# A change to a kernel

A Trainium2 kernel in raw Bass. Each change is traced through the code before it is run; then its result is given, and at the end why.

## The inputs

The reference program's inputs, by name, type and shape:

~~~text
x: float32 [2, 1024, 256]
ctx_1024: float32 [2, 77, 256]
mask_Bx1xS2_if1: int32 [2, 1, 77]
L0_attn_w_attn: float32 [256, 768]
L0_attn_b_attn: float32 [768]
L0_attn_w_proj: float32 [256, 256]
L0_attn_b_proj: float32 [256]
L0_xattn_Wq: float32 [256, 256]
L0_xattn_bq: float32 [256]
L0_xattn_Wk: float32 [256, 256]
L0_xattn_bk: float32 [256]
L0_xattn_Wv: float32 [256, 256]
L0_xattn_bv: float32 [256]
L0_xattn_Wo: float32 [256, 256]
L0_xattn_bo: float32 [256]
L0_ffn_centroids: float32 [8, 256]
L0_ffn_ln_g: float32 [8, 256]
L0_ffn_ln_b: float32 [8, 256]
L0_ffn_w1: float32 [8, 1024, 256]
L0_ffn_b1: float32 [8, 1024]
L0_ffn_w2: float32 [8, 256, 1024]
L0_ffn_b2: float32 [8, 256]
L1_attn_W_qkv: float32 [256, 3072]
L1_attn_b_qkv: float32 [3072]
L1_attn_W_out: float32 [1024, 256]
L1_attn_b_out: float32 [256]
L1_xattn_w_q: float32 [256, 256]
L1_xattn_b_q: float32 [256]
L1_xattn_w_k: float32 [256, 256]
L1_xattn_b_k: float32 [256]
L1_xattn_w_v: float32 [256, 256]
L1_xattn_b_v: float32 [256]
L1_xattn_w_o: float32 [256, 256]
L1_xattn_b_o: float32 [256]
L1_ffn_ln1_w: float32 [256]
L1_ffn_ln2_w: float32 [256]
L1_ffn_wq: float32 [256, 256]
L1_ffn_wk: float32 [256, 256]
L1_ffn_wv: float32 [256, 256]
L1_ffn_wo: float32 [256, 256]
L1_ffn_gate_w: float32 [8, 256]
L1_ffn_w1: float32 [8, 512, 256]
L1_ffn_w2: float32 [8, 256, 512]
L1_ffn_w3: float32 [8, 512, 256]
~~~

## The kernel

This version passes the check below. Parts that the changes do not touch are left out, as marked.

~~~python
import numpy as np
import concourse.bass as bass
from concourse import mybir
from contextlib import ExitStack
F32 = mybir.dt.float32
BF16 = mybir.dt.bfloat16
I32 = mybir.dt.int32
ALU = mybir.AluOpType
ACT = mybir.ActivationFunctionType
AX = mybir.AxisListType
B, S, D = 2, 1024, 256
T = B * S
P = 128
NT = T // P
KD = D // P
C = 256
NC = T // C
CT = C // P
SC = 77
HEADS = 16
E = 8
R = 256
NEG = -1.0e30
MASKED = -4.0e9
EPS = 1e-5
def two_halves(eng, n, step):
    step((0, 0, 0), None)
    step((1, 1, 0), (0, 0, 0))
    with eng.Fori(0, n // 2 - 1) as i:
        step((2 * i + 2, 0, i + 1), (2 * i + 1, 1, i))
        step((2 * i + 3, 1, i + 1), (2 * i + 2, 0, i + 1))
    step(None, (n - 1, 1, n // 2 - 1))
def in_stages(eng, n, step):
    step((0, 0, 0), None, None)
    step((1, 1, 0), (0, 0, 0), None)
    step((2, 0, 1), (1, 1, 0), (0, 0, 0))
    with eng.Fori(0, n // 2 - 2) as i:
        step((2 * i + 3, 1, i + 1), (2 * i + 2, 0, i + 1), (2 * i + 1, 1, i))
        step((2 * i + 4, 0, i + 2), (2 * i + 3, 1, i + 1), (2 * i + 2, 0, i + 1))
    step((n - 1, 1, n // 2 - 1), (n - 2, 0, n // 2 - 1), (n - 3, 1, n // 2 - 2))
    step(None, (n - 1, 1, n // 2 - 1), (n - 2, 0, n // 2 - 1))
    step(None, None, (n - 1, 1, n // 2 - 1))
def in_thirds(eng, n, step):
    assert (n - 2) % 3 == 0
    step((0, 0, 0), None)
    step((1, 1, 0), (0, 0, 0))
    with eng.Fori(0, (n - 2) // 3) as i:
        step((3 * i + 2, 2, i), (3 * i + 1, 1, i))
        step((3 * i + 3, 0, i + 1), (3 * i + 2, 2, i))
        step((3 * i + 4, 1, i + 1), (3 * i + 3, 0, i + 1))
    step(None, (n - 1, 1, (n - 2) // 3))
def wait(eng, sem, value):
    if not isinstance(value, int) or value > 0:
        eng.wait_ge(sem, value)
class Stage:
    def __init__(self, nc, name):
        self.nc, self.name, self.ctx, self.sems = nc, name, ExitStack(), []
    def __enter__(self):
        return self
    def __exit__(self, *_):
        if self.sems:
            self.nc.clear_and_free_semaphores(self.sems)
            self.nc.all_engine_barrier()
        self.ctx.close()
    def sb(self, name, shape, dt=F32):
        return self.ctx.enter_context(self.nc.sbuf_tensor(f"{self.name}_{name}", shape, dt))
    def ps(self, name, shape, dt=F32):
        return self.ctx.enter_context(self.nc.psum_tensor(f"{self.name}_{name}", shape, dt))
    def sem(self, name):
        self.sems.append(self.nc.alloc_semaphore(name=f"{self.name}_{name}"))
        return self.sems[-1]
    def block(self):
        return self.nc.Block()
def setup_stage(nc, G, x):
    with Stage(nc, "init") as st:
        filled, shaped, loaded, done = st.sem("filled"), st.sem("shaped"), st.sem("loaded"), st.sem("done")
        mS = st.sb("maskS", [P, P])
        mT = st.sb("maskT", [P, P])
        with st.block() as block:
            @block.sync
            def _(sp):
                sp.dma_start(G["X"][:], x.rearrange("(t p) d -> p t d", p=P)).then_inc(loaded, 16)
                sp.wait_ge(loaded, 16)
            @block.gpsimd
            def _(pool):
                for t in (G["ident"], mS, mT, G["sel16"], G["sel64"]):
                    pool.memset(t[:], 0.0).then_inc(filled, 1)
                pool.memset(G["eps"][:], EPS)
                pool.memset(G["lower"][:], 1.0).then_inc(filled, 1)
                pool.memset(G["ones"][:], 1.0)
                pool.wait_ge(filled, 6)
                def select(t, view, pattern, base, mult, op, fill):
                    pool.affine_select(out=view, in_=view, compare_op=op, fill=fill, base=base,
                                       pattern=pattern, channel_multiplier=mult).then_inc(shaped, 1)
                select(None, G["ident"][:], [[-1, P]], 0, 1, ALU.not_equal, 1.0)
                select(None, mS[:], [[-1, P]], 0, 1, ALU.is_ge, NEG)
                select(None, mT[:], [[1, P]], 0, -1, ALU.is_ge, NEG)
                select(None, G["sel16"][:].rearrange("p (a r) -> p a r", r=32), [[-32, 4], [0, 32]], -16, 1,
                       ALU.not_equal, 1.0)
                select(None, G["sel64"][:], [[0, 64]], -64, 1, ALU.not_equal, 1.0)
                select(None, G["lower"][:], [[1, P]], 0, -1, ALU.is_gt, 0.0)
            @block.vector
            def _(dve):
                dve.wait_ge(shaped, 6)
                dve.tensor_copy(G["identb"][:], G["ident"][:])
                dve.tensor_copy(G["maskS"][:], mS[:])
                dve.tensor_copy(G["maskT"][:], mT[:]).then_inc(done, 1)
def token_stage(nc, G, tag, *, norm, attn=None, resid=None, units=(), rope=False, wide=None,
                wf=None, bf=None, fscale=None, wv=None, bv=None, heads_group=4, hd=16, outs=None, gate=None,
                ln2=None):
    kf = attn[1].shape[0] // P if attn else 0
    narrow = attn is not None and len(attn[0].shape) == 4
    n_units = len(units)
    n_rot = n_units if rope else 0
    v_cols = wv.shape[1] if wv is not None else 0
    v_parts = max(1, v_cols // 512)
    n_rows_units = CT * v_parts if wv is not None else (CT if gate is not None else 0)
    NU = n_units + n_rot + n_rows_units
    SETS = [list(range(s, min(s + 4, n_units))) for s in range(0, n_units, 4)]
    NS = len(SETS)
    USET = len(SETS[0]) if SETS else 0
    RP = 4 if NU >= 4 else 2
    assert 2 * NU % RP == 0 and (NS <= 1 or NS % 2 == 0)
    passes = 1 if norm in ("ln", "rms") else 2
    dve_frees = [u >= n_units + n_rot or rope for u in range(NU)]
    with Stage(nc, tag) as st:
        if attn:
            ot = [st.sb(f"attnT{p}", [P, kf, C]) for p in range(2)]
            wo = st.sb("wo", [P, kf, D])
            bo = st.sb("bo", [P, CT, D])
        nf = wf.shape[1] if wf is not None else 0
        wfs = st.sb("wf", [P, KD, nf]) if nf else None
        bfs = st.sb("bf", [P, nf // P]) if bf is not None else None
        fsc = st.sb("fscale", [P, KD]) if fscale is not None else None
        wvs = st.sb("wv", [P, KD, v_cols]) if wv is not None else None
        bvs = st.sb("bv", [P, v_cols]) if bv is not None else None
        wg = st.sb("wg", [P, KD, E]) if gate is not None else None
        ln2s = st.sb("ln2", [P, CT, D]) if ln2 is not None else None
        if rope:
            cos = st.sb("cos", [P, T])
            sin = st.sb("sin", [P, T])
            t1 = st.sb("t1", [P, 4, C])
            t2 = st.sb("t2", [P, 4, C])
        xn = [st.sb(f"xn{p}", [P, CT, D]) for p in range(2)]
        xT = [st.sb(f"xT{p}", [P, KD, C]) for p in range(2)]
        stats = st.sb("stats", [P, CT, 6])
        mv = st.sb("mv", [P, CT, 2])
        ms = st.sb("ms", [P, CT, 2])
        sd = st.sb("sd", [P, CT, 1])
        rs = st.sb("rs", [P, CT, 1])
        if NS:
            fo = [st.sb(f"f{p}", [P, USET, C]) for p in range(2)]
        if NS and wide is None:
            rr = [st.sb(f"r{p}", [P, USET, C]) for p in range(2)]
            parts = [st.sb(f"parts{p}", [P, USET, 3, C], BF16) for p in range(2)]
        HPG = v_cols // hd if wv is not None else 0
        if HPG:
            vst = [st.sb(f"v{p}", [P, CT, HPG, hd + 1]) for p in range(2)]
        psY = [st.ps(f"psY{p}", [P, CT, D]) for p in range(2)]
        psX = [st.ps(f"psX{p}", [P, CT, KD, P]) for p in range(2)]
        psP = [st.ps(f"psP{p}", [P, 512]) for p in range(RP)]
        w_ld, o_ld = st.sem("weights_loaded"), [st.sem(f"attn_loaded{p}") for p in range(2)]
        y_ready, y_free = st.sem("y_ready"), st.sem("y_free")
        var_ready, sd_ready = st.sem("var_ready"), st.sem("sd_ready")
        xn_ready, turned, xT_ready = st.sem("xn_ready"), st.sem("turned"), st.sem("xT_ready")
        pu_ready, act_free, dve_free = st.sem("proj_ready"), st.sem("proj_free_act"), st.sem("proj_free_dve")
        parts_ready = st.sem("parts_ready")
        f_out = [st.sem(f"f_stored{p}") for p in range(2)]
        v_out = [st.sem(f"v_stored{p}") for p in range(2)]
        kept = st.sem("kept")
        loads = []
        if attn:
            loads += [(wo[:], attn[1].rearrange("(k p) n -> p k n", p=P))]
            if attn[2] is not None:
                loads += [(bo[:, t, :], attn[2].partition_broadcast(P)) for t in range(CT)]
        if nf:
            loads += [(wfs[:], wf.rearrange("(k p) n -> p k n", p=P))]
        if bf is not None:
            loads += [(bfs[:], bf)]
        if fscale is not None:
            loads += [(fsc[:], fscale)]
        if wv is not None:
# ... lines 183 to 192 left out
        def set_buffer(piece, s):
            c, p, r = piece
            return (p, r) if NS == 1 else (s % 2, c * (NS // 2) + s // 2)
# ... lines 196 to 235 left out
            def _(sp):
                for dst, src in loads:
                    sp.dma_start(dst, src).then_inc(w_ld, 16)
                def step(front, back):
                    if front and attn:
                        c, p, r = front
                        wait(sp, y_ready, c - 1)
                        if narrow:
                            view = attn[0].rearrange("(k e) o f t -> e k o f t", e=2)
                            for e in range(2):
                                sp.dma_start(ot[p][64 * e:64 * (e + 1), :, :],
                                             view[e, :, bass.ds(r, 1), :, C * p:C * (p + 1)].rearrange(
                                                 "k o f t -> f (k o) t")).then_inc(o_ld[p], 16)
                        else:
                            sp.dma_start(ot[p][:], attn[0][:, bass.ds(c * C, C)].rearrange("(k p) t -> p k t", p=P)
                                         ).then_inc(o_ld[p], 16)
                    if back and wide is not None:
                        store(sp, back)
                two_halves(sp, NC, step)
                if wide is not None:
                    all_stored(sp)
                sp.wait_ge(w_ld, n_loads)
            @block.gpsimd
            def _(pool):
                if outs is None and not NS or wide is not None:
                    return
                two_halves(pool, NC, lambda front, back: store(pool, back) if back else None)
                all_stored(pool)
# ... lines 264 to 326 left out
            def _(act):
                def step(front, back):
                    if front:
                        c, p, r = front
                        for q in range(passes):
                            act.wait_ge(var_ready, c * passes + q + 1)
                            src = mv[:, :, 1:2] if not (norm == "rms" or (norm == "ln_rms" and q)) else ms[:, :, 1:2]
                            act.activation(sd[:], src, ACT.Sqrt, bias=G["eps"][:]).then_inc(sd_ready, 1)
                    if back:
                        c, p, r = back
                        if isinstance(c, int) and c == 0:
                            act.wait_ge(w_ld, n_loads)
                        for s in range(NS):
                            b, uses = set_buffer(back, s)
                            us = SETS[s]
                            if not rope:
                                wait(act, f_out[b], uses * store_per_use)
                                for i, u in enumerate(us):
                                    act.wait_ge(pu_ready, c * NU + u + 1)
                                    slot = (p * NU + u) % RP
                                    bias = bfs[:, u:u + 1] if bf is not None else 0.0
                                    act.activation(fo[b][:, i, :], psP[slot][:, 0:C], ACT.Identity if bf is not None
                                                   else ACT.Copy, bias=bias).then_inc(act_free, 1)
                    if front:
                        c, p, r = front
                        act.wait_ge(turned, c + 1)
                        wait(act, pu_ready, (c - 1) * NU)
                        if fscale is None:
                            act.activation(xT[p][:].rearrange("p k (t q) -> p t k q", q=P), psX[p][:], ACT.Copy
                                           ).then_inc(xT_ready, 1)
                        else:
                            act.activation(xT[p][:, 0, :].rearrange("p (t q) -> p t q", q=P), psX[p][:, :, 0, :],
                                           ACT.Copy, scale=fsc[:, 0:1])
                            act.activation(xT[p][:, 1, :].rearrange("p (t q) -> p t q", q=P), psX[p][:, :, 1, :],
                                           ACT.Copy, scale=fsc[:, 1:2]).then_inc(xT_ready, 1)
                two_halves(act, NC, step)
# ... lines 363 to 482 left out
def context_stage(nc, G, tag, ctxT, wk, bk, wv, bv, mask, k_out, v_out, mask_out):
    W = B * SC
# ... lines 485 to 500 left out
            def _(sp):
                sp.dma_start(cT[:], ctxT.rearrange("(k p) t -> p k t", p=P)).then_inc(loaded, 16)
                sp.dma_start(wks[:], wk.rearrange("(k p) n -> p k n", p=P)).then_inc(loaded, 16)
                sp.dma_start(wvs[:], wv.rearrange("(k p) n -> p k n", p=P)).then_inc(loaded, 16)
                sp.dma_start(bks[:], bk).then_inc(loaded, 16)
                sp.dma_start(bvs[:], bv.partition_broadcast(SC)).then_inc(loaded, 16)
                if mask is not None:
                    sp.dma_start(mi[:], mask.rearrange("b a s -> (b a s)").partition_broadcast(P)).then_inc(loaded, 16)
                sp.wait_ge(done, 1)
                for hg in range(HEADS // 4):
                    at = hg % 2 * 64
                    for b in range(B):
                        sp.dma_start(k_out[:, hg, b].rearrange("i f s -> f i s"),
                                     parts[at:at + 64, hg // 2, :, b * SC:(b + 1) * SC]).then_inc(stored, 16)
                for b in range(B):
                    sp.dma_start(v_out[:, b].rearrange("g p x -> p g x"),
                                 v[:, b].rearrange("p (g h) x -> p g (h x)", h=4)).then_inc(stored, 16)
                if mask is not None:
                    for hg in range(HEADS // 4):
                        sp.dma_start(mask_out[hg * B:(hg + 1) * B].rearrange("(a b) h s -> a b h s", a=1), mb[:]
                                     ).then_inc(stored, 16)
                sp.wait_ge(stored, 16 * (HEADS // 4 * B + B + (HEADS // 4 if mask is not None else 0)))
            @block.tensor
            def _(pe):
                pe.wait_ge(loaded, 16 * (n - 1))
                for m in range(KD):
                    for k in range(KD):
                        pe.matmul(psK[m][:, 0:W], wks[:, k, m * P:(m + 1) * P], cT[:, k, :], start=(k == 0),
                                  stop=(k == KD - 1))
                for b in range(B):
                    for k in range(KD):
                        mm = pe.matmul(psV[b][0:SC, 0:D], cT[:, k, b * SC:(b + 1) * SC], wvs[:, k, :],
                                       start=(k == 0), stop=(k == KD - 1))
                mm.then_inc(ready, 1)
            @block.vector
            def _(dve):
                dve.memset(v[:, :, :, 16:17], 1.0)
                dve.wait_ge(loaded, 16 * (n - 1))
                if mask is not None:
                    dve.tensor_scalar(mf[:], mi[:], 0.0, None, ALU.not_equal)
                    dve.drain()
                    for b in range(B):
                        for h in range(4):
                            dve.tensor_scalar(mb[:, b, h, :], mf[0:1, b * SC:(b + 1) * SC], -MASKED, MASKED,
                                              ALU.mult, ALU.add)
                dve.wait_ge(ready, 1)
                for m in range(KD):
                    dve.tensor_scalar(f[:, m, :], psK[m][:, 0:W], bks[:, m:m + 1], None, ALU.add)
                    if mask is not None:
                        dve.drain()
                        dve.tensor_tensor(f[:, m, :], f[:, m, :], mf[:], ALU.mult)
                dve.drain()
                dve.tensor_copy(parts[:, :, 0, :], f[:])
                dve.drain()
                dve.tensor_tensor(r[:], f[:], parts[:, :, 0, :], ALU.subtract)
                dve.drain()
                dve.tensor_copy(parts[:, :, 1, :], r[:])
                dve.drain()
                dve.tensor_tensor(parts[:, :, 2, :], r[:], parts[:, :, 1, :], ALU.subtract)
                for b in range(B):
                    ins = dve.tensor_tensor(v[:, b, :, 0:16], psV[b][0:SC, 0:D].rearrange("p (h r) -> p h r", r=16),
                                            bvs[:].rearrange("p (h r) -> p h r", r=16), ALU.add)
                dve.drain()
                dve.memset(G["tick"][:], 0.0).then_inc(done, 1)
Q_PARTS = (0, 0, 1, 1, 0, 2)
K_PARTS = (0, 1, 0, 1, 2, 0)
def spread(costs_front, costs_back, first):
    work, total = np.cumsum(costs_back[first:]), sum(costs_front)
    done = np.cumsum(costs_front)
    return [0] * first + [int(np.searchsorted(done, w / work[-1] * total * (1 + 1e-9), side="right")) for w in work]
def attention_stage(nc, G, tag, *, q, k, v, o, causal=False, cross=False, mask=None, sums=None):
    H, hd = 4, 16
    n_groups = (HEADS // H) * B
    KT = [(0, SC)] if cross else [(i * P, P) for i in range(S // P)]
    NK = SC if cross else S
    QT = S // P
# ... lines 577 to 581 left out
    NS = len(units1)
    ugs = [(qh, i, max(0, k0 - 512 * qh) if causal else 0) for qh in range(2) for i, (k0, _) in enumerate(KT)
           if not causal or k0 < 512 * (qh + 1)]
    NUG, NST = len(ugs), len(ugs) * H
    HALF = [ug[0] for ug in ugs].index(1) * H
    RING = 3
    VC = H * (hd + 1)
    VT = 1 if cross else QT
    n_turns = 1 if cross else 2
    TR = H * QT // n_turns
    if not cross:
        due = spread([(t + 1) * P if causal else S for t, _ in units1],
                     [512 - ugs[u // H][2] for u in range(NST)], 0)
        INVERT_AT = NS // 2 if causal else NS // 4
    with Stage(nc, tag) as st:
# ... lines 597 to 625 left out
        stored = [st.sem(f"stored{p}") for p in range(3)]
        n_ld = 2 * len(Q_PARTS) + (mask is not None) + 1
        with st.block() as block:
            @block.sync
# ... lines 630 to 693 left out
            def _(pool):
                for p in (1, 2):
                    pool.memset(ks[p][base:K2], 1.0)
                    pool.drain()
                    if mask is not None:
                        pool.memset(qs[p][base:K2], 1.0)
                        pool.drain()
                if sums is not None:
                    pool.memset(rec[:], 0.0)
                    pool.drain()
                pool.memset(pool_tick[:], 0.0).then_inc(ones_set[1], 1)
                def step(front, back):
                    if back:
                        g, p, r = back
                        if sums is not None:
                            pool.wait_ge(inv_in, 16 * H * (g + 1))
                        else:
                            pool.wait_ge(rec_done, g + 1)
                        wait(pool, stored[p], r * H * 16)
                        pool.tensor_tensor(on[p][:], osb[p][:], rec[:], ALU.mult).then_inc(o_done, 1)
                        pool.wait_ge(o_done, g + 1)
                        for h in range(H):
                            pool.dma_start(o.rearrange("g o f t -> (g o) f t")[bass.ds(2 * g, 2), 16 * h:16 * h + 16]
                                           .rearrange("a f t -> f a t"),
                                           on[p][32 * h:32 * h + 16, :].rearrange("f (a t) -> f a t", a=2)
                                           ).then_inc(stored[p], 16)
                in_thirds(pool, n_groups, step)
                for p in range(3):
                    pool.wait_ge(stored[p], (n_groups - p + 2) // 3 * H * 16)
            @block.tensor
            def _(pe):
# ... lines 725 to 753 left out
                def rows_units(front, first, last):
                    for s in range(first, last):
                        rows_unit(front, s)
                        if n_turns == 2 and s == NS // 2:
                            turn_max(front, 0)
                def turn_max(front, w):
                    g = front[0]
                    pe.wait_ge(s_free, g * NS + (w + 1) * NS // n_turns)
                    part = (mx[:] if n_turns == 1 else mx[:, w:w + 1]).rearrange("p a h t -> p (a h t)")
                    pe.transpose(ps1[1][0:TR, 0:P], part, G["ident"][:]).then_inc(mt_ready, 1)
# ... lines 764 to 805 left out
                def step(front, back):
                    if front and (cross or not back):
                        pe.wait_ge(ld[front[1]], 16 * n_ld * (front[2] + 1))
                        rows_units(front, 0, NS)
                    if not back:
# ... lines 811 to 818 left out
                    for u in range(NST):
# ... lines 820 to 831 left out
                        if front and due[u] > s:
                            if s == 0:
                                pe.wait_ge(ld[front[1]], 16 * n_ld * (front[2] + 1))
                            rows_units(front, s, due[u])
                            s = due[u]
# ... lines 837 to 843 left out
            def _(act):
                def step(front, back):
                    if not back:
                        return
                    g, p, r = back
                    for u in range(NST):
                        ug, h = u // H, u % H
                        qh, i, c0 = ugs[ug]
                        rows = KT[i][1]
                        act.wait_ge(st_ready, g * NST + u + 1)
                        if h == 0 and ug >= RING:
                            act.wait_ge(pv_done, g * NUG + ug - RING + 1)
                        act.activation(pr[ug % RING][0:rows, h, c0:512], ps2[u % 2][0:rows, 0:512 - c0], ACT.Exp,
                                       scale=scale).then_inc(ex_done, 1)
                    act.wait_ge(pv_done, (g + 1) * NUG)
                    wait(act, o_done, g - 1)
                    act.activation(osb[p][:], psO[:], ACT.Copy).then_inc(o_copied, 1)
                in_thirds(act, n_groups, step)
# ... lines 862 to 921 left out
def wide_attention_stage(nc, G, tag, *, q, k, v, o):
    hd = 64
    n_groups = HEADS * B
    QT = S // P
    scale = float(hd) ** -0.5
    NS = QT
    NST = 2 * QT
    RING = 8
    NADD = NST - 2
    added_at = lambda u: u + 1 if u < 2 else u - 1
    FIRST_ROWS, LAST_ROWS = 5, 13
    due = [min(NS, max(0, -(-NS * (u + 1 - FIRST_ROWS) // (LAST_ROWS - FIRST_ROWS)))) for u in range(NST)]
    TURN = LAST_ROWS + 1
    with Stage(nc, tag) as st:
# ... lines 936 to 959 left out
        stored = [st.sem(f"stored{p}") for p in range(2)]
        n_ld = 2
        with st.block() as block:
            @block.sync
            def _(sp):
                sp.wait_ge(ones_set, 1)
                def step(front, back):
                    if front:
                        g, p, r = front
                        feats, cols = bass.ds(r * 64, 64), slice(p * S, (p + 1) * S)
                        wait(sp, st_ready, (g - 1) * NST)
                        sp.dma_start(kf[p][0:64, :], k[feats, cols]).then_inc(ld[p], 16)
                        sp.dma_start(qf[p][0:64, :], q[feats, cols]).then_inc(ld[p], 16)
                        wait(sp, pv_done, (g - 1) * QT)
                        sp.dma_start(vs[p][:].rearrange("p t x -> p (t x)"),
                                     v[bass.ds(r, 1), :, p * QT:(p + 1) * QT, :].rearrange("g p t x -> p (g t x)")
                                     ).then_inc(vld[p], 16)
                        sp.wait_ge(neg_ready, g + 1)
                        sp.dma_start(qf[p][64:65, :].rearrange("p (t q) -> p t q", q=P),
                                     neg[p][:]).then_inc(mld[p], 16)
                two_halves(sp, n_groups, step)
            @block.gpsimd
            def _(pool):
                def step(front, back):
                    if back:
                        g, p, r = back
                        for u in range(2, NST):
                            i, h = u // 2, u % 2
                            if i == 1:
                                wait(pool, lb_ready, g)
                            elif h == 0:
                                pool.drain()
                            pool.wait_ge(ex_done, g * NST + u + 1)
                            pool.tensor_tensor(sums[h][:], pr[h][:] if i == 1 else sums[h][:], pr[u % RING][:],
                                               ALU.add).then_inc(added, 1)
                            if u == NST // 2 and (not isinstance(g, int) or g > 0):
                                store(g - 1, 1 - p, r if p else r - 1)
                        if not front:
                            store(g, p, r)
                def store(g, p, r):
                    pool.wait_ge(o_done, g + 1)
                    for h in range(2):
                        pool.dma_start(o[bass.ds(r * 64, 64), p * S + 512 * h:p * S + 512 * (h + 1)],
                                       on[p][64 * h:64 * (h + 1), :]).then_inc(stored[p], 16)
                two_halves(pool, n_groups, step)
                for p in range(2):
                    pool.wait_ge(stored[p], n_groups // 2 * 2 * 16)
            @block.tensor
            def _(pe):
                pe.wait_ge(ones_set, 1)
                def rows_unit(front, s):
                    g, p, r = front
                    if s == 0:
                        pe.wait_ge(cast, g + 1)
                    if s >= 2:
                        pe.wait_ge(s_free, g * NS + s - 1)
                    elif s == 1:
                        wait(pe, neg_ready, g)
                    else:
                        wait(pe, s_free, g * NS - 1)
                    for a in range(0, S, 512):
                        mm = pe.matmul(ps1[s % 2][:, a:a + 512], qs[:, s * P:(s + 1) * P], ks[:, a:a + 512],
                                       start=True, stop=True)
                    mm.then_inc(s_ready, 1)
                def turn_max(front):
                    pe.wait_ge(s_free, (front[0] + 1) * NS)
                    pe.transpose(ps1[1][0:QT, 0:P], mx[:], G["ident"][:]).then_inc(mt_ready, 1)
                def cols_unit(back, u):
                    g, p, r = back
                    i, h = u // 2, u % 2
                    if u >= 2:
                        pe.wait_ge(ex_done, g * NST + u - 1)
                    pe.matmul(ps2[u % 2][:], kf[p][:, i * P:(i + 1) * P], qf[p][:, 512 * h:512 * (h + 1)],
                              start=True, stop=True).then_inc(st_ready, 1)
                def values_unit(back, i):
                    g, p, r = back
                    pe.wait_ge(ex_done, g * NST + 2 * i + 2)
                    if i == 0:
                        pe.wait_ge(vld[p], 16 * (r + 1))
                        wait(pe, o_copied, g)
                    for h in range(2):
                        mm = pe.matmul(psO[64 * h:64 * (h + 1), :], vs[p][:, i, 0:hd], pr[(2 * i + h) % RING][:],
                                       start=(i == 0), stop=(i == QT - 1))
                    mm.then_inc(pv_done, 1)
                def spread_sums(g):
                    pe.wait_ge(added, (g + 1) * NADD)
                    wait(pe, rec_done, g)
                    for h in range(2):
                        mm = pe.matmul(psL[64 * h:64 * (h + 1), :], G["ones"][:, 0:64], sums[h][:],
                                       start=True, stop=True)
                    mm.then_inc(lb_ready, 1)
                def step(front, back):
                    if not back:
                        for s in range(NS):
                            rows_unit(front, s)
                        turn_max(front)
                        return
                    g, p, r = back
                    later = not isinstance(g, int) or g > 0
                    s = 0
                    pe.wait_ge(mld[p], 16 * (r + 1))
                    for u in range(NST):
                        cols_unit(back, u)
                        if u == 1 and later:
                            spread_sums(g - 1)
                        if u % 2 and u >= 3:
                            values_unit(back, u // 2 - 1)
                        if front:
                            for s in range(s, due[u]):
                                rows_unit(front, s)
                            s = due[u]
                            if u == TURN:
                                turn_max(front)
                    values_unit(back, QT - 1)
                    if not front:
                        spread_sums(g)
                two_halves(pe, n_groups, step)
            @block.scalar
            def _(act):
                def step(front, back):
                    if not back:
                        return
                    g, p, r = back
                    for u in range(NST):
                        act.wait_ge(st_ready, g * NST + u + 1)
                        if u >= RING:
                            act.wait_ge(pv_done, g * QT + (u - RING) // 2 + 1)
                            act.wait_ge(added, g * NADD + added_at(u - RING))
                        elif not isinstance(g, int) or g > 0:
                            last = max(w for w in range(NST) if w % RING == u)
                            act.wait_ge(pv_done, g * QT - QT + last // 2 + 1)
                            act.wait_ge(added, g * NADD - NADD + added_at(last))
                        act.activation(pr[u % RING][:], ps2[u % 2][:], ACT.Exp, scale=scale).then_inc(ex_done, 1)
                    act.wait_ge(pv_done, (g + 1) * QT)
                    wait(act, o_done, g)
                    act.activation(osb[:], psO[:], ACT.Copy).then_inc(o_copied, 1)
                two_halves(act, n_groups, step)
            @block.vector
            def _(dve):
                for p in range(2):
                    dve.memset(kf[p][64:65, :], 1.0)
                dve.drain()
                dve.memset(G["tick"][:], 0.0).then_inc(ones_set, 1)
                def normalize(g, p, r):
                    dve.wait_ge(lb_ready, g + 1)
                    dve.reciprocal(rec[:], psL[:]).then_inc(rec_done, 1)
                    dve.drain()
                    wait(dve, stored[p], r * 2 * 16)
                    dve.wait_ge(o_copied, g + 1)
                    dve.tensor_tensor(on[p][:], osb[:], rec[:], ALU.mult).then_inc(o_done, 1)
                def step(front, back):
                    if front:
                        g, p, r = front
                        if back and (not isinstance(g, int) or g > 1):
                            normalize(g - 2, p, r - 1)
                        dve.wait_ge(ld[p], 16 * n_ld * (r + 1))
                        wait(dve, s_ready, g * NS)
                        dve.tensor_copy(qs[:], qf[p][0:hd, :])
                        dve.tensor_copy(ks[:], kf[p][0:hd, :]).then_inc(cast, 1)
                        for s in range(NS):
                            dve.wait_ge(s_ready, g * NS + s + 1)
                            dve.tensor_reduce(mx[:, s:s + 1], ps1[s % 2][:], AX.X, ALU.max).then_inc(s_free, 1)
                        wait(dve, mld[p], 16 * r)
                        dve.wait_ge(mt_ready, g + 1)
                        dve.tensor_scalar(neg[p][:], ps1[1][0:QT, 0:P], -1.0, None, ALU.mult).then_inc(neg_ready, 1)
                    elif back:
                        g, p, r = back
                        normalize(g - 1, 1 - p, r)
                        normalize(g, p, r)
                two_halves(dve, n_groups, step)
def n_pieces(K):
    n = K * T // R + E - 1
    return n + n % 2
def route_stage(nc, G, tag, K, rows, sorted_rows, table, place, weight):
    NJ = n_pieces(K)
    KN = K * NT
    with Stage(nc, tag) as st:
        lg = G["logits"]
        iota_i, iota = st.sb("iota_i", [P, NT, E], I32), st.sb("iota", [P, NT, E])
        start_i, starts = st.sb("start_i", [P, NJ], I32), st.sb("starts", [P, NJ])
        top = st.sb("top", [P, K, NT])
        eq, cand, l2 = st.sb("eq", [P, NT, E]), st.sb("cand", [P, NT, E]), st.sb("l2", [P, NT, E])
        first = st.sb("first", [P, NT])
        oh = st.sb("onehot", [P, KN, E])
        tot = [st.sb(f"tot{i}", [P, KN, E]) for i in range(2)]
        count, count_i = st.sb("count", [P, E]), st.sb("count_i", [P, E], I32)
        basee = st.sb("base", [P, E])
        pos = st.sb("pos", [P, KN, E])
        posr = st.sb("posr", [P, KN])
        ex, owner = st.sb("ex", [P, NT]), st.sb("owner", [P, NJ])
        ge = st.sb("ge", [P, NJ])
        zero = st.sb("zero", [P, 2, D])
        psB, psT_ = st.ps("before", [P, KN * E]), st.ps("totals", [P, KN * E])
        iotas, oh_ready, counted = st.sem("iotas"), st.sem("oh_ready"), st.sem("counted")
        exp_in, exp_out = st.sem("exp_in"), st.sem("exp_out")
        zeroed, cleared, placed, sent = st.sem("zeroed"), st.sem("cleared"), st.sem("placed"), st.sem("sent")
        with st.block() as block:
            @block.gpsimd
            def _(pool):
                pool.iota(iota_i[:], pattern=[[0, NT], [1, E]], base=0, channel_multiplier=0)
                pool.iota(start_i[:], pattern=[[R, NJ]], base=0, channel_multiplier=0).then_inc(iotas, 1)
                pool.wait_ge(placed, 1)
                pool.wait_ge(cleared, NJ * 16)
                for k in range(K):
                    for t in range(NT):
                        pool.indirect_dma_start(
                            sorted_rows, bass.IndirectOffsetOnAxis(ap=place[:, k * NT + t:k * NT + t + 1], axis=0),
                            rows[:, t, :], None).then_inc(sent, 16)
                pool.wait_ge(sent, K * NT * 16)
            @block.sync
            def _(sp):
                sp.wait_ge(zeroed, 1)
                for j in range(NJ):
                    sp.dma_start(sorted_rows[j * R:(j + 1) * R, :].rearrange("(t p) d -> p t d", p=P), zero[:]
                                 ).then_inc(cleared, 16)
                sp.wait_ge(cleared, NJ * 16)
            @block.tensor
            def _(pe):
                pe.wait_ge(oh_ready, 1)
                flat = oh[:].rearrange("p s e -> p (s e)")
                pe.matmul(psB[:], G["lower"][:], flat, start=True, stop=True)
                pe.matmul(psT_[:], G["ones"][:], flat, start=True, stop=True).then_inc(counted, 1)
            @block.scalar
            def _(act):
                act.wait_ge(exp_in, 1)
                act.activation(ex[:], first[:], ACT.Exp).then_inc(exp_out, 1)
            @block.vector
            def _(dve):
                def op(ins):
                    dve.drain()
                op(dve.memset(zero[:], 0.0))
                dve.memset(G["tick"][:], 0.0).then_inc(zeroed, 1)
                dve.wait_ge(iotas, 1)
                op(dve.tensor_copy(iota[:], iota_i[:]))
                op(dve.tensor_copy(starts[:], start_i[:]))
                op(dve.tensor_copy(l2[:], lg[:]))
                for k in range(K):
                    sel = oh[:, k * NT:(k + 1) * NT, :]
                    op(dve.tensor_reduce(top[:, k, :], l2[:], AX.X, ALU.max))
                    op(dve.tensor_tensor(eq[:], l2[:], top[:, k, :].unsqueeze(2).broadcast_to([P, NT, E]), ALU.is_equal))
                    op(dve.tensor_scalar(cand[:], iota[:], -float(E), None, ALU.add))
                    op(dve.tensor_tensor(cand[:], cand[:], eq[:], ALU.mult))
                    op(dve.tensor_reduce(first[:], cand[:], AX.X, ALU.min))
                    op(dve.tensor_scalar(first[:], first[:], float(E), None, ALU.add))
                    op(dve.tensor_tensor(sel, iota[:], first[:].unsqueeze(2).broadcast_to([P, NT, E]), ALU.is_equal))
                    if k + 1 < K:
                        op(dve.scalar_tensor_tensor(l2[:].rearrange("p t e -> p (t e)"), sel.rearrange("p t e -> p (t e)"),
                                                    NEG, l2[:].rearrange("p t e -> p (t e)"), ALU.mult, ALU.add))
                dve.memset(G["tick"][:], 0.0).then_inc(oh_ready, 1)
                if K == 1:
                    op(dve.tensor_scalar(first[:], top[:, 0, :], -1.0, None, ALU.mult))
                else:
                    op(dve.tensor_tensor(first[:], top[:, 1, :], top[:, 0, :], ALU.subtract))
                dve.memset(G["tick"][:], 0.0).then_inc(exp_in, 1)
                dve.wait_ge(counted, 1)
                op(dve.tensor_copy(tot[0][:].rearrange("p s e -> p (s e)"), psT_[:]))
                a, d = 0, 1
                while d < KN:
                    dve.tensor_copy(tot[1 - a][:, 0:d, :], tot[a][:, 0:d, :])
                    op(dve.tensor_tensor(tot[1 - a][:, d:, :], tot[a][:, d:, :], tot[a][:, 0:KN - d, :], ALU.add))
                    a, d = 1 - a, 2 * d
                op(dve.tensor_scalar(count_i[:], tot[a][:, KN - 1, :], float(R - 1), None, ALU.add))
                shift = R.bit_length() - 1
                op(dve.tensor_scalar(count_i[:], count_i[:], shift, shift, ALU.logical_shift_right,
                                     ALU.logical_shift_left))
                op(dve.tensor_copy(count[:], count_i[:]))
                op(dve.memset(basee[:], 0.0))
                for e in range(1, E):
                    op(dve.tensor_tensor(basee[:, e:e + 1], basee[:, e - 1:e], count[:, e - 1:e], ALU.add))
                op(dve.tensor_tensor(pos[:], psB[:].rearrange("p (s e) -> p s e", e=E),
                                     basee[:].unsqueeze(1).broadcast_to([P, KN, E]), ALU.add))
                op(dve.tensor_tensor(pos[:, 1:, :], pos[:, 1:, :], tot[a][:, 0:KN - 1, :], ALU.add))
                op(dve.tensor_tensor(pos[:], pos[:], oh[:], ALU.mult))
                op(dve.tensor_reduce(posr[:], pos[:], AX.X, ALU.add))
                op(dve.tensor_copy(place[:], posr[:]))
                dve.memset(G["tick"][:], 0.0).then_inc(placed, 1)
                op(dve.memset(owner[:], 0.0))
                for e in range(1, E):
                    op(dve.tensor_scalar(ge[:], starts[:], basee[:, e:e + 1], None, ALU.is_ge))
                    op(dve.tensor_tensor(owner[:], owner[:], ge[:], ALU.add))
                op(dve.tensor_copy(table[:], owner[0:1, :]))
                dve.wait_ge(exp_out, 1)
                op(dve.tensor_scalar(first[:], ex[:], 1.0, None, ALU.add))
                op(dve.reciprocal(weight[:, 0, :], first[:]))
                if K == 2:
                    op(dve.tensor_tensor(weight[:, 1, :], ex[:], weight[:, 0, :], ALU.mult))
def expert_stage(nc, G, tag, K, sorted_rows, results, table, *, F, w1, w2, w3=None, b1=None, b2=None, g=None, b=None):
    NJ = n_pieces(K)
    NF = F // P
    RT = R // P
    UP = NF * (2 if w3 is not None else 1)
    affine = g is not None
    with Stage(nc, tag) as st:
        xg = [st.sb(f"xg{p}", [P, RT, D]) for p in range(2)]
        xT = [st.sb(f"xT{p}", [P, KD, R]) for p in range(2)]
        w1s = [st.sb(f"w1_{p}", [P, KD, F]) for p in range(2)]
        w3s = [st.sb(f"w3_{p}", [P, KD, F]) for p in range(2)] if w3 is not None else None
        w2s = [st.sb(f"w2_{p}", [P, NF, D]) for p in range(2)]
        if affine:
            gb = [st.sb(f"gb{p}", [P, 2, KD]) for p in range(2)]
            b1s = [st.sb(f"b1_{p}", [P, NF]) for p in range(2)]
            b2s = [st.sb(f"b2_{p}", [P, RT, D]) for p in range(2)]
        gate = st.sb("gated", [P, 2, R])
        h = [st.sb(f"h{p}", [P, NF, R]) for p in range(2)]
        yo = [st.sb(f"y{p}", [P, RT, D]) for p in range(2)]
        psX = [st.ps(f"psX{p}", [P, RT, KD, P]) for p in range(2)]
        psU = [st.ps(f"psU{i}", [P, 512]) for i in range(4)]
        psD = [st.ps(f"psD{p}", [P, RT, D]) for p in range(2)]
        ld = [st.sem(f"loaded{p}") for p in range(2)]
        turned, xT_ready = st.sem("turned"), st.sem("xT_ready")
        u_ready, u_free, gated = st.sem("up_ready"), st.sem("up_free"), st.sem("gate_ready")
        d_ready, y_ready = st.sem("down_ready"), st.sem("y_ready")
        stored = [st.sem(f"stored{p}") for p in range(2)]
        n_ld = 16 * (4 if not affine else 8)
        with st.block() as block:
            @block.sync
            def _(sp):
                def step(front, back):
                    if front:
                        j, p, r = front
                        e = sp.value_load(table[0:1, bass.ds(j, 1)], min_val=0, max_val=E - 1)
                        wait(sp, d_ready, j - 1)
                        sp.dma_start(xg[p][:], sorted_rows[bass.ds(j * R, R), :].rearrange("(t p) d -> p t d", p=P)
                                     ).then_inc(ld[p], 16)
                        pairs = [(w1s[p], w1)] + ([(w3s[p], w3)] if w3 is not None else []) + [(w2s[p], w2)]
                        for dst, src in pairs:
                            sp.dma_start(dst[:], src[bass.ds(e, 1), :, :].rearrange("e (k p) n -> p (e k) n", p=P)
                                         ).then_inc(ld[p], 16)
                        if affine:
                            for i, src in enumerate((g, b)):
                                sp.dma_start(gb[p][:, i, :], src[bass.ds(e, 1), :, :].rearrange("e p k -> p (e k)")
                                             ).then_inc(ld[p], 16)
                            sp.dma_start(b1s[p][:], b1[bass.ds(e, 1), :, :].rearrange("e p k -> p (e k)")
                                         ).then_inc(ld[p], 16)
                            for t in range(RT):
                                sp.dma_start(b2s[p][:, t, :], b2[bass.ds(e, 1), :].broadcast_to([P, D])
                                             ).then_inc(ld[p], 16)
                    if back:
                        j, p, r = back
                        sp.wait_ge(y_ready, j + 1)
                        sp.dma_start(results[bass.ds(j * R, R), :].rearrange("(t p) d -> p t d", p=P), yo[p][:]
                                     ).then_inc(stored[p], 16)
                two_halves(sp, NJ, step)
                for p in range(2):
                    sp.wait_ge(stored[p], NJ // 2 * 16)
            @block.tensor
            def _(pe):
                def step(front, back):
                    if back:
                        j, p, r = back
                        pe.wait_ge(xT_ready, j + 1)
                        for n in range(UP):
                            if not (isinstance(j, int) and j == 0 and n < 4):
                                pe.wait_ge(u_free, j * UP + n - 3)
                            ws = w1s if w3 is None or n % 2 == 0 else w3s
                            m = n if w3 is None else n // 2
                            for k in range(KD):
                                mm = pe.matmul(psU[n % 4][:, 0:R], ws[p][:, k, m * P:(m + 1) * P], xT[p][:, k, :],
                                               start=(k == 0), stop=(k == KD - 1))
                            mm.then_inc(u_ready, 1)
                        pe.wait_ge(u_free, (j + 1) * UP)
                        wait(pe, y_ready, j - 1)
                        for t in range(RT):
                            for m in range(NF):
                                mm = pe.matmul(psD[p][:, t, :], h[p][:, m, t * P:(t + 1) * P], w2s[p][:, m, :],
                                               start=(m == 0), stop=(m == NF - 1))
                        mm.then_inc(d_ready, 1)
                    if front:
                        j, p, r = front
                        pe.wait_ge(ld[p], n_ld * (r + 1))
                        wait(pe, xT_ready, j - 1)
                        for t in range(RT):
                            for k in range(KD):
                                mm = pe.transpose(psX[p][:, t, k, :], xg[p][:, t, k * P:(k + 1) * P], G["ident"][:])
                        mm.then_inc(turned, 1)
                two_halves(pe, NJ, step)
            @block.scalar
            def _(act):
                def step(front, back):
                    if back:
                        j, p, r = back
                        for m in range(NF if w3 is not None else 0):
                            act.wait_ge(u_ready, j * UP + 2 * m + 1)
                            if m >= 2:
                                act.wait_ge(u_free, j * UP + 2 * (m - 1))
                            act.activation(gate[:, m % 2, :], psU[2 * m % 4][:, 0:R], ACT.Silu).then_inc(gated, 1)
                    if front:
                        j, p, r = front
                        act.wait_ge(turned, j + 1)
                        wait(act, d_ready, j - 1)
                        for k in range(KD):
                            dst = xT[p][:, k, :].rearrange("p (t q) -> p t q", q=P)
                            if affine:
                                ins = act.activation(dst, psX[p][:, :, k, :], ACT.Identity, scale=gb[p][:, 0, k:k + 1],
                                                     bias=gb[p][:, 1, k:k + 1])
                            else:
                                ins = act.activation(dst, psX[p][:, :, k, :], ACT.Copy)
                        ins.then_inc(xT_ready, 1)
                two_halves(act, NJ, step)
            @block.vector
            def _(dve):
                def step(front, back):
                    if not back:
                        return
                    j, p, r = back
                    if w3 is None:
                        for n in range(UP):
                            dve.wait_ge(u_ready, j * UP + n + 1)
                            dve.tensor_scalar(h[p][:, n, :], psU[n % 4][:, 0:R], b1s[p][:, n:n + 1], 0.0, ALU.add,
                                              ALU.max).then_inc(u_free, 1)
                    else:
                        for m in range(NF):
                            dve.wait_ge(gated, j * NF + m + 1)
                            dve.wait_ge(u_ready, j * UP + 2 * m + 2)
                            dve.tensor_tensor(h[p][:, m, :], psU[(2 * m + 1) % 4][:, 0:R], gate[:, m % 2, :],
                                              ALU.mult).then_inc(u_free, 2)
                    dve.wait_ge(d_ready, j + 1)
                    wait(dve, stored[p], 16 * r)
                    if affine:
                        dve.tensor_tensor(yo[p][:], psD[p][:], b2s[p][:], ALU.add).then_inc(y_ready, 1)
                    else:
                        dve.tensor_copy(yo[p][:], psD[p][:]).then_inc(y_ready, 1)
                two_halves(dve, NJ, step)
def combine_stage(nc, G, tag, K, results, place, weight, add, out=None):
    with Stage(nc, tag) as st:
        got = st.sb("got", [P, K * NT, D])
        fetched, ready, stored = st.sem("fetched"), st.sem("ready"), st.sem("stored")
        X = G["X"]
        with st.block() as block:
            @block.gpsimd
            def _(pool):
                for t in range(NT):
                    for k in range(K):
                        pool.indirect_dma_start(
                            got[:, t * K + k, :], None, results,
                            bass.IndirectOffsetOnAxis(ap=place[:, k * NT + t:k * NT + t + 1], axis=0)
                        ).then_inc(fetched, 16)
            @block.vector
            def _(dve):
                dve.tensor_tensor(X[:], X[:], add[:], ALU.add)
                dve.drain()
                dve.wait_ge(fetched, 16 * K * NT)
                for k in range(K):
                    for t in range(NT):
                        ins = dve.scalar_tensor_tensor(X[:, t, :], got[:, t * K + k, :], weight[:, k, t:t + 1],
                                                       X[:, t, :], ALU.mult, ALU.add)
                        if k == K - 1:
                            ins.then_inc(ready, 1)
                    dve.drain()
            @block.sync
            def _(sp):
                if out is not None:
                    for t in range(NT):
                        sp.wait_ge(ready, t + 1)
                        sp.dma_start(out[t * P:(t + 1) * P, :], X[:, t, :]).then_inc(stored, 16)
                    sp.wait_ge(stored, 16 * NT)
def decoder(nc, A, out):
    G = {"cos": A["cos"], "sin": A["sin"]}
    Q16 = nc.dram_tensor("q16_scratch", (3, HEADS // 4, 2 * B, 64, 512), BF16, kind="Internal").ap()
    K16 = nc.dram_tensor("k16_scratch", (3, HEADS // 4, 2 * B, 64, 512), BF16, kind="Internal").ap()
    V16 = nc.dram_tensor("v16_scratch", (HEADS // 4, 2 * B, P, 4, 4 * 17), F32, kind="Internal").ap()
    QKW = nc.dram_tensor("qk_wide_scratch", (2048, T), F32, kind="Internal").ap()
    VW = nc.dram_tensor("vw_scratch", (HEADS, P, NT, 65), F32, kind="Internal").ap()
    CK = [nc.dram_tensor(f"ctx_k_scratch{i}", (3, HEADS // 4, B, 64, SC), BF16, kind="Internal").ap() for i in range(2)]
    CV = [nc.dram_tensor(f"ctx_v_scratch{i}", (HEADS // 4, B, SC, 4 * 17), F32, kind="Internal").ap() for i in range(2)]
    CM = nc.dram_tensor("mask_scratch", (HEADS // 4 * B, 4, SC), BF16, kind="Internal").ap()
    OA = nc.dram_tensor("attn_scratch", (HEADS // 4, 2 * B, 64, 512), F32, kind="Internal").ap()
    SU = nc.dram_tensor("sums_scratch", (2, 3, 4 * S), F32, kind="Internal").ap()
    OW = nc.dram_tensor("attn_wide_scratch", (1024, T), F32, kind="Internal").ap()
    SR = nc.dram_tensor("sorted_scratch", (n_pieces(2) * R, D), F32, kind="Internal").ap()
    RE = nc.dram_tensor("results_scratch", (n_pieces(2) * R, D), F32, kind="Internal").ap()
    def units(*scratches):
        return [[scr[:, 2 * m + e] for e in range(2)] for scr in scratches for m in range(2)]
    a16 = dict(q=Q16, k=K16, v=V16, o=OA, sums=SU)
# ... lines 1434 to 1471 left out
def layout(inputs):
# ... lines 1473 to 1483 left out
    table = lambda t: c(np.tile(t.T.astype(np.float32), (P // hd, B)))
# ... lines 1485 to 1516 left out
def kernel(**inputs):
# ... lines 1518 to 1521 left out
    for name, a in layout(inputs).items():
        arrays[f"in_{name}"] = a
        args[name] = nc.dram_tensor(f"in_{name}", a.shape, mybir.dt.from_np(a.dtype), kind="ExternalInput").ap()
    out = nc.dram_tensor("out", (T, D), F32, kind="ExternalOutput").ap()
# ... lines 1526 to 1529 left out
~~~

## The check

Each version is built for the chip and then run in the instruction-level simulator with its race detector on. The run must end, and the outputs must be finite and agree with the reference within bounds. A version can fail by a data race, a semaphore race, a deadlock, NaN or inf, wrong values, a read of memory that it has not written, or a refusal by the build. The simulator fills memory that was never written with NaN and refuses most reads of bytes that still belong to an earlier tile.

## Change 1, to the kernel above

~~~diff
--- before.py
+++ after.py
@@ -19,7 +19,7 @@
 SC = 77
 HEADS = 16
 E = 8
-R = 256
+R = 128
 NEG = -1.0e30
 MASKED = -4.0e9
 EPS = 1e-5
@@ -1133,6 +1133,7 @@
 def route_stage(nc, G, tag, K, rows, sorted_rows, table, place, weight):
     NJ = n_pieces(K)
     KN = K * NT
+    NCLEAR = NJ * R // (2 * P)
     with Stage(nc, tag) as st:
         lg = G["logits"]
         iota_i, iota = st.sb("iota_i", [P, NT, E], I32), st.sb("iota", [P, NT, E])
@@ -1159,7 +1160,7 @@
                 pool.iota(iota_i[:], pattern=[[0, NT], [1, E]], base=0, channel_multiplier=0)
                 pool.iota(start_i[:], pattern=[[R, NJ]], base=0, channel_multiplier=0).then_inc(iotas, 1)
                 pool.wait_ge(placed, 1)
-                pool.wait_ge(cleared, NJ * 16)
+                pool.wait_ge(cleared, NCLEAR * 16)
                 for k in range(K):
                     for t in range(NT):
                         pool.indirect_dma_start(
@@ -1169,10 +1170,10 @@
             @block.sync
             def _(sp):
                 sp.wait_ge(zeroed, 1)
-                for j in range(NJ):
-                    sp.dma_start(sorted_rows[j * R:(j + 1) * R, :].rearrange("(t p) d -> p t d", p=P), zero[:]
+                for j in range(NCLEAR):
+                    sp.dma_start(sorted_rows[2 * P * j:2 * P * (j + 1), :].rearrange("(t p) d -> p t d", p=P), zero[:]
                                  ).then_inc(cleared, 16)
-                sp.wait_ge(cleared, NJ * 16)
+                sp.wait_ge(cleared, NCLEAR * 16)
             @block.tensor
             def _(pe):
                 pe.wait_ge(oh_ready, 1)
~~~

### Trace

1. The hunks, in order.
   - `R = 256` becomes `R = 128`. This reaches `n_pieces`, SR and RE sizes, `start_i`, the `count_i` rounding, and in `expert_stage` RT, `xg`, `xT`, `b2s`, `gate`, `h`, `yo`, `psX`, `psD` and the load loop.
   - `NCLEAR = NJ * R // (2 * P)` is a new Python integer in `route_stage`.
   - Pool's wait on `cleared` becomes `NCLEAR * 16`.
   - SP's clearing loop runs NCLEAR trips of 2 * P rows, with its closing wait changed alike.

2. Piece counts. For K=2, `K * T // R + E - 1` = 32 + 7 = 39, made even: 40 (it was 24). For K=1, 16 + 7 = 23, made 24. SR and RE hold 40 * 128 = 5120 rows. Padded counts sum to at most 4096 + 8 * 127 = 5112 rows, so every place fits.

3. Does clearing still cover all rows, with matching shapes? K=2: NCLEAR = 5120 // 256 = 20; trip 0 covers rows 0–255, trip 10 rows 2560–2815, trip 19 rows 4864–5119. K=1: 12 trips over 3072 rows. Each destination view is `[P, 2, D]`, the shape of `zero`. `cleared` ends at 320 or 192, exactly what Pool and SP wait for, so no partial count can release the scatter. Closed.

4. Does routing arithmetic follow R? The offset is `float(R - 1)` = 127, and `R.bit_length() - 1` = 7, so the shifts round to 128. `starts` runs 0, 128, ..., 4992, well within exact fp32. `owner`, `ge` and `starts` are all NJ wide. `table` is allocated in the omitted part of decoder; `tensor_copy(table[:], owner[0:1, :])` shows it must be NJ wide, but its allocation is unseen.

5. PSUM in `expert_stage`. `psX` and `psD` shrink to `[P, 1, 2, 128]` and `[P, 1, 256]`, 1 KiB each. If allocation packs them, psX0 and psX1 share one 2 KiB bank, as do psD0 and psD1. The Trainium skill's PSUM page says two engines on one bank and quadrant at once collide, even at disjoint columns. Can PE transpose piece j+1 while ACT reads piece j's psX? In PE's step, back for piece j first does `pe.wait_ge(xT_ready, j + 1)`, ahead of the front transposes; ACT has finished piece j. Closed.

6. Can PE write psD for piece j+1 while DVE reads piece j's? PE waits `u_free` at `(j + 2) * UP`; those increments come from DVE operations queued after DVE's psD read of piece j. The skill calls VectorE's queue strict FIFO. The `start` flag of one psD clears bits of a neighbour whose accumulation is already over. Closed even if packed.

7. Shapes with RT = 1: `xT[p][:, k, :]` rearranges to `[P, 1, 128]`, matching `psX[p][:, :, k, :]`. `psU[n % 4][:, 0:R]` reads 128 columns, which the matmul wrote from `xT`. The down matmul runs t = 0 only. These agree.

8. Do load counts follow RT? `n_ld = 16 * (4 if not affine else 8)` is a constant. Without affine: xg, w1, w3, w2 make 4, which is 64. With affine, w3 is None (DVE's w3-less branch reads `b1s`, which exists only under affine): xg, w1, w2 are 3; `gb` twice makes 5; `b1s` makes 6; then `for t in range(RT)` adds `b2s`. At R = 256, RT = 2 gave 8, agreeing with the constant. At R = 128, RT = 1 gives 7: 112 increments per piece against 128.

9. Run the affine stage. SP's first step issues piece 0, and `ld[0]` ends at 112. PE's first step waits `pe.wait_ge(ld[p], n_ld * (r + 1))` with r = 0: 128. SP's second step loads piece 1 onto `ld[1]`, then waits `sp.wait_ge(y_ready, 1)`. `y_ready` needs DVE, which needs `u_ready` from PE. The next load onto `ld[0]`, piece 2, lies behind that wait. ACT waits on `turned`, also from PE. Nothing can raise `ld[0]` by the missing 16.

10. Is affine used? The calls in decoder are left out. The g, b, b1 and b2 arguments and the ReLU branch serve nothing else, so an affine call is very probable. The non-affine stage would run through with 4 loads.

11. Forecast: clearing, routing and shared PSUM banks hold. The affine expert stage should stop at its first piece on every schedule, `ld[0]` at 112 and PE waiting for 128. No earlier fault was found, so a deadlock is expected.

Verdict before the run: it deadlocks (chance of passing: 4 in 100).

### Result

The version deadlocked.

~~~text
DeadlockException: Deadlock detected!
simulate(): machine quiescent with 53 timeline(s) still parked — deadlock:
  core 0 I-7827: parked on SemWait { wait: SyncWait { sync_type: semaphore, id: 108, ant_name: Some("e2_y_ready"), wait_mode: sem_ge_imm, wait_value: Some(1), wait_reg: None }, receive_overhead_ns: 0 }
  core 0 I-7938: parked on SemWait { wait: SyncWait { sync_type: semaphore, id: 100, ant_name: Some("e2_loaded0"), wait_mode: sem_ge_imm, wait_value: Some(128), wait_reg: None }, receive_overhead_ns: 29 }
  core 0 I-8142: parked on SemWait { wait: SyncWait { sync_type: semaphore, id: 102, ant_name: Some("e2_turned"), wait_mode: sem_ge_imm, wait_value: Some(1), wait_reg: None }, receive_overhead_ns: 8 }
[cut]
~~~

## Trying a fix

Steps 8 and 9 found this. I-7938 is PE wanting 128 on `e2_loaded0`, which stops at 112; I-7827 is SP wanting `e2_y_ready` 1, and I-8142 is ACT wanting `e2_turned` 1. The constant 8 in `n_ld` must follow RT: six loads plus RT. The message is cut.

~~~diff
--- before.py
+++ after.py
@@ -1272,5 +1272,5 @@
         d_ready, y_ready = st.sem("down_ready"), st.sem("y_ready")
         stored = [st.sem(f"stored{p}") for p in range(2)]
-        n_ld = 16 * (4 if not affine else 8)
+        n_ld = 16 * (4 if not affine else 6 + RT)
         with st.block() as block:
             @block.sync
~~~

With RT = 1 the affine wait becomes 112 for each piece, exactly what `xg`, `w1s`, `w2s`, two `gb`, `b1s` and one `b2s` load supply; the plain branch keeps 64. No tensor or semaphore is added. The remaining risks are a table allocation in left-out lines that does not follow `n_pieces`, and `psX` or `psD` halves sharing a bank, which the existing waits appear to order. A pass is likely. Chance of passing: 90 in 100.

The patched version passed the check.

The run confirms that the count was the only fault the check met; it says nothing of a chip, where the patched version was not run. The patch cures the fault: PE still waits for all loads of a piece, so no order is added or lost, and the halved pieces stay. The printed lines show no other place to mend. The table's allocation, which the forecast named as a risk, lies in left-out lines.

## Why change 1 failed

The deciding rule comes from the code: a wait for at least a count cannot end if the increments that can reach it sum to less. Before the change the literal 8 was right only because `RT = R // P` was 2. A chip would hang too, since the Trainium skill's DMA page has each full completion add 16.

The trace in hindsight. Steps 8 and 9 decided it, and their counts hold. The reason that step 8 gives for `w3` being None under affine shows only the converse, that a stage without `w3` must be affine. The deadlock supplies the rest: with `w3` loaded too, an affine piece would make eight loads at RT = 1, and the wait for 128 would be met. The message shows the target; the reachable total comes from counting the loads in the code.

Step 10 rested on left-out lines of decoder, "very probable"; the target of 128 settles it, because `e2_turned` is still awaited at 1, so PE is at piece 0, where the non-affine target would be 64.

What steps 3 to 6 conclude about clearing, rounding and shared PSUM banks, and the width of `table` that step 4 left open, is not contradicted: the patched version, which differs only in `n_ld`, passed. That pass settles nothing about the chip.

To carry over. When a tile-size constant changes, recount every semaphore target written as a literal against the loops that increment it, per branch: here one load loop ran over `RT` while `n_ld` kept 8.
